# A change to a kernel

A Trainium2 kernel in raw Bass. Each change is traced through the code before it is run; then its result is given, and at the end why.

## The inputs

From the reference program:

~~~python
kernel_name = 'mk_conv_preact_d2_conv_nchw32_r4_3a4aba'
~~~

The reference program's inputs, by name, type and shape:

~~~text
x: float32 [8, 32, 128, 128]
L0_conv_weight: float32 [32, 32, 3, 3]
L0_conv_bias: float32 [32]
L1_conv_weight1: float32 [32, 32, 36]
L1_conv_weight2: float32 [32, 32, 36]
~~~

## The kernel

This version passes the check below. Parts that the changes do not touch are left out, as marked.

~~~python
from contextlib import ExitStack
import numpy as np
import concourse.bass as bass
from concourse import mybir
F32 = mybir.dt.float32
F16 = mybir.dt.float16
I32 = mybir.dt.int32
ALU = mybir.AluOpType
ACT = mybir.ActivationFunctionType
AX = mybir.AxisListType
ABSMAX = bass.bass_isa.ReduceOp.absmax
B, C, IMG = 8, 32, 128
P = 128
QUADS = 4
BLK = IMG // 2
COLS = BLK * BLK
PAD = BLK + 2
BANK = 512
ROWS = BANK // BLK
UNITS = 4
UBANKS = 2
UCOLS = UBANKS * BANK
UROWS = UBANKS * ROWS
SLOTS = 3
A_ROWS = [0, 2 * ROWS + 1, 4 * ROWS + 1, 6 * ROWS + 1, BLK]
H_ROWS = [0, ROWS + 1, 2 * ROWS + 1, 4 * ROWS + 1, 6 * ROWS + 1, BLK]
C1_BANKS = [0, 2, 4, 6, 7, 8]
C1_PARTS = len(C1_BANKS) - 1
H_PIECES = len(H_ROWS) - 1
ACT_STATS = 1
TAPS = 9
KEEP_H, KEEP_LAST_H, KEEP_Q, KEEP_A = 8, 24, 18, 22
KSIZE = 36
GN_MEMBERS = 2 * QUADS
IN_MEMBERS = QUADS
MAXV = 127.0
ROUND = 12582912.0
GN_EPS = 1e-5
IN_EPS = 1e-5
SLOPE = 0.2
WMAX_STEP = 17
ACT_SCALE = 256.0
W_SCALE = 1024.0
def disco_psi():
    h, w, cutoff, nr, nphi = 64, 64, 0.02, 6, 7
    r_max = int(np.floor(cutoff * (min(h, w) - 1)))
    iy, ix = np.meshgrid(np.arange(-r_max, r_max + 1), np.arange(-r_max, r_max + 1), indexing="ij")
    y, x = iy * (1.0 / (h - 1)), ix * (1.0 / (w - 1))
# ... lines 49 to 53 left out
    for j in range(1, nr):
        rad = np.maximum(0.0, 1.0 - np.abs(r - j * dr) / dr) * inside
        for k in range(nphi):
            d = np.abs(np.mod(phi - k * dphi + np.pi, 2.0 * np.pi) - np.pi)
            basis.append(rad * np.maximum(0.0, 1.0 - d / dphi))
    return np.stack(basis).astype(np.float32)
def shape_constants():
    p = np.arange(P)
    quad, ch = p // C, p % C
    same_group = (ch[:, None] // 2 == ch[None, :] // 2)
    same_channel = (ch[:, None] == ch[None, :])
    gn_mask = (np.arange(GN_MEMBERS)[None, :] == (quad + QUADS * (ch % 2))[:, None])
    in_mask = (np.arange(IN_MEMBERS)[None, :] == quad[:, None])
    plain, scaled = [1.0, 1.0, 1.0], [1.0, 1.0 / ACT_SCALE, 1.0 / ACT_SCALE ** 2]
    masks = np.concatenate([np.kron(gn_mask, plain), np.kron(gn_mask, scaled),
                            np.kron(in_mask, scaled), np.kron(in_mask, plain)], axis=1)
    return np.concatenate([same_group, same_channel, masks], axis=1).astype(np.float32)
def conv_block_kernel(nc, x_d, w0_d, bias_d, w12_d, const_d, out_d):
    psi = disco_psi()
    with ExitStack() as ctx:
        def sb(name, shape, dt):
            return ctx.enter_context(nc.sbuf_tensor(name, shape, dt))
        def sem(name):
            return ctx.enter_context(nc.semaphore(name))
        xs = sb("xs", [P, B * COLS], F32)
        hi = [sb(f"hi{p}", [P, PAD, PAD], F16) for p in range(2)]
        lo = [sb(f"lo{p}", [P, PAD, PAD], F16) for p in range(2)]
        wide = [sb(f"wide{p}", [P, COLS], F32) for p in range(2)]
        scaled = sb("scaled", [P, UCOLS], F32)
        kernels = scaled[0:C, :].bitcast(F16)
        k0 = kernels[:, 0:TAPS * C].rearrange("p (k o) -> p k o", o=C)
        k12 = kernels[:, TAPS * C:5 * TAPS * C].rearrange("p (v k o) -> p v k o", v=4, o=C)
        own0 = sb("own0", [P, 2, 2, C], F16)
        side0 = sb("side0", [P, 2, 2, C], F16)
        vert0 = sb("vert0", [P, 2, 2, C], F16)
        corn0 = sb("corn0", [P, 2, 2, C], F16)
        own12 = sb("own12", [P, 4, 2, 2, C], F16)
        side12 = sb("side12", [P, 4, 2, 2, C], F16)
        vert12 = sb("vert12", [P, 4, 2, 2, C], F16)
        const = sb("const", [P, 2 * P + 6 * (GN_MEMBERS + IN_MEMBERS)], F32)
        bias = sb("bias", [P, 1], F32)
# ... lines 95 to 112 left out
        STAGES = ("x", "x1", "c1", "c2")
        bn = {s: sb(f"bn_{s}", [P, UNITS * UBANKS, 6], F32) for s in STAGES[:-1]}
        bn["c2"] = sb("bn_c2_mixed", [P, 3 * ACT_STATS + 6 * UBANKS * (UNITS - ACT_STATS)], F32)
        c2_sum = sb("c2_sum", [P, ACT_STATS], F32)
        c2_square = sb("c2_square", [P, ACT_STATS], F32)
# ... lines 118 to 127 left out
        def staged(cols):
            nonlocal stage_at
            v = xs[:, stage_at:stage_at + cols]
            stage_at += cols
            return v
        w12 = staged(2 * KSIZE * C)[0:C].rearrange("p (v k o) -> p v k o", v=2, k=KSIZE)
        kern = staged(2 * TAPS * C)[0:C].rearrange("p (v k o) -> p v k o", v=2, k=TAPS)
        kern_s = staged(2 * TAPS * C)[0:C].rearrange("p (v k o) -> p v k o", v=2, k=TAPS)
        w0 = staged(TAPS * C)[0:C]
        w0_s = staged(TAPS * C)[0:C]
        ring = ctx.enter_context(nc.psum_tensor("ring", [P, SLOTS, UBANKS, BANK], F32))
        gathered_gn = ctx.enter_context(nc.psum_tensor("gathered_gn", [P, BANK], F32))
        gathered_in = ctx.enter_context(nc.psum_tensor("gathered_in", [P, BANK], F32))
        gather_ps = {s: (gathered_gn if s in ("x", "x1") else gathered_in)[:, at:at + 3 * members[s]]
                     for s, at in (("x", 0), ("x1", 0), ("c1", 0), ("c2", BANK // 2))}
        gather_w = {s: const[:, 0:P] if s in ("x", "x1") else const[:, P:2 * P] for s in STAGES}
        mask, at = {}, 2 * P
        for s in STAGES:
            mask[s] = const[:, at:at + 3 * members[s]].rearrange("p (j e) -> p j e", e=3)
            at += 3 * members[s]
        small_in = sem("small_in")
        x_in = [sem(f"x_in{par}") for par in range(2)]
        w_step = sem("w_step")
        wmax_done = sem("wmax_done")
        kernels_ready = sem("kernels_ready")
        weights_ready = sem("weights_ready")
        x_summed = sem("x_summed")
        neg_mean_done = sem("neg_mean_done")
        own_x_step = sem("own_x_step")
        gn_wide = [sem(f"gn_wide{par}") for par in range(2)]
        gn_max = sem("gn_max")
        amax_step = sem("amax_step")
        sx_done = sem("sx_done")
        q_step = sem("q_step")
        quant_known = sem("quant_known")
        stat_bn = {s: sem(f"stat_bn_{s}") for s in STAGES}
        stat_step = {s: sem(f"stat_step_{s}") for s in STAGES}
        spread_ready = {s: sem(f"spread_ready_{s}") for s in STAGES}
        gathered = {s: sem(f"gathered_{s}") for s in STAGES}
        moments_ready = {s: sem(f"moments_ready_{s}") for s in STAGES}
        pool_step = {s: sem(f"pool_step_{s}") for s in STAGES}
        centre_ready = sem("centre_ready")
        norm_ready = {s: sem(f"norm_ready_{s}") for s in STAGES}
        q_scaled = sem("q_scaled")
        q_ready = sem("q_ready")
        a_ready = sem("a_ready")
        h_norm = sem("h_norm")
        h_act = sem("h_act")
        h_ready = sem("h_ready")
        a_low = sem("a_low")
        h_low = sem("h_low")
        conv_done = [sem(f"conv{v}_done") for v in range(3)]
        x1_done = sem("x1_done")
        taken = [x1_done] + [sem(f"conv{v}_taken") for v in (1, 2)]
        c2_summed = sem("c2_summed")
        h2_norm = sem("h2_norm")
        h2_act = sem("h2_act")
        out_ready = sem("out_ready")
        stored = sem("stored")
        def hold(eng, semaphore, value):
            eng.wait_ge(semaphore, value)
            eng.nop(nofuse=True)
        def xs_cols(b, u, n=UCOLS):
            return xs[:, bass.ds(b * COLS + u * UCOLS, n)]
        def grid(ap):
            return ap.rearrange("p (r c) -> p r c", c=BLK)
        def inner(tile, u):
            return tile[:, 1 + u * UROWS:1 + (u + 1) * UROWS, 1:1 + BLK]
        def wide_u(par, u):
            return wide[par][:, u * UCOLS:(u + 1) * UCOLS]
        def rows_of(tile, r0, r1):
            return tile[:, 1 + r0:1 + r1, 1:1 + BLK]
        def wide_rows(par, r0, r1):
            return wide[par][:, r0 * BLK:r1 * BLK]
        def slot_ap(n):
            return ring[:, n % SLOTS, :, :].rearrange("p b c -> p (b c)")
        POOL_GN = [*range(2, B, 2), B - 3]
        def x_moments(par):
            return moments_x2 if par else moments["x"]
        FIRST = {1: 0, 0: 4, 2: 8}
        block = ctx.enter_context(nc.Block())
        @block.sync
        def _(sp):
            def load(b, par):
                sp.dma_start(xs_cols(b, 0, COLS), x_d[bass.ds(b, 1), :, :].rearrange("b p n -> (b p) n")
                             ).then_inc(x_in[par], 16)
            sp.dma_start(w12.rearrange("p v k o -> p (v k o)"), w12_d[:, :]).then_inc(small_in, 16)
            sp.dma_start(w0, w0_d[:, :]).then_inc(small_in, 16)
            sp.dma_start(bias[:], bias_d[:, :]).then_inc(small_in, 16)
            sp.dma_start(const[:], const_d[:, :]).then_inc(small_in, 16)
            load(0, 0)
            load(1, 1)
            with sp.Fori(0, B // 2 - 2) as i:
                for par in range(2):
                    sp.wait_ge(x_in[par], 16 * (i + 1))
                    load(2 * i + 2 + par, par)
            sp.wait_ge(kernels_ready, 1)
            for par in range(2):
                sp.wait_ge(x_in[par], 16 * (B // 2 - 1))
                load(B - 2 + par, par)
            with sp.Fori(0, B - 1) as b:
                for half in range(2):
                    sp.wait_ge(out_ready, UNITS * (b + 2) + 2 * half + 2)
                    sp.dma_start(out_d[bass.ds(b, 1), :, 2 * half * UCOLS:2 * (half + 1) * UCOLS]
                                 .rearrange("b p n -> (b p) n"),
                                 xs_cols(b, 2 * half, 2 * UCOLS)).then_inc(stored, 16)
            for u in range(UNITS):
                sp.wait_ge(out_ready, UNITS * (B + 1) + u + 1)
                sp.dma_start(out_d[B - 1, :, u * UCOLS:(u + 1) * UCOLS],
                             xs_cols(B - 1, u)).then_inc(stored, 16)
            sp.wait_ge(stored, 16 * (2 * (B - 1) + UNITS))
        @block.scalar
        def _(act):
            def assemble(kernel, own, side, vert, corn):
                k = kernel.rearrange("p (ty tx) o -> p tx ty o", ty=3)
                last = None
                for qx in range(2):
                    for qy in range(2):
                        q = slice(C * (2 * qx + qy), C * (2 * qx + qy + 1))
                        nc.scalar.copy(own[q, :, :, :], k[:, 1 - qx:3 - qx, 1 - qy:3 - qy, :])
                        dx = -1 if qx else 1
                        nc.scalar.copy(side[q, 1 - qx, :, :], k[:, 1 - dx, 1 - qy:3 - qy, :])
                        dy = -1 if qy else 1
                        last = nc.scalar.copy(vert[q, :, 1 - qy, :], k[:, 1 - qx:3 - qx, 1 - dy, :])
                        if corn is not None:
                            last = nc.scalar.copy(corn[q, 1 - qx, 1 - qy, :], k[:, 1 - dx, 1 - dy, :])
                return last
            def assemble12(v):
                return assemble(k12[:, v, :, :], own12[:, v], side12[:, v], vert12[:, v], None)
            act.wait_ge(kernels_ready, 1)
            assemble(k0, own0, side0, vert0, corn0)
            for v in range(2):
                assemble12(v)
            def gn_x(b, par):
                hold(act, norm_ready["x"], b + 1)
                hold(act, gn_max, b + 1)
                nc.scalar.activation(wide[par][:], xs_cols(b, 0, COLS), ACT.Identity,
                                     bias=gn_shift[:, bass.ds(b, 1)],
                                     scale=gn_scale[:, bass.ds(b, 1)]).then_inc(gn_wide[par], 1)
            def x_sums(b, n, par=0):
                junk = [tile[1][:, 1:1 + BLK, 1:1 + BLK] for tile in (hi, lo)]
                hold(act, x_in[par], 16 * (n + 1) if par == 0 else 16 * (B // 2))
                nc.scalar.activation(junk[0], grid(xs_cols(b, 0, COLS)), ACT.Identity, scale=-1.0 / COLS,
                                     accum_out=x_neg_mean[:, bass.ds(b, 1)]).then_inc(neg_mean_done, 1)
                hold(act, neg_mean_done, n)
                nc.scalar.activation(junk[1], grid(xs_cols(b, 0, COLS)), ACT.Square, bias=x_neg_mean[:, bass.ds(b, 1)],
                                     accum_out=x_square[:, bass.ds(b, 1)]).then_inc(x_summed, 1)
# ... lines 275 to 283 left out
            def quant_affine(b, par, u):
                if u or not isinstance(b, int) or b:
                    hold(act, q_ready, UNITS * b + u)
                nc.scalar.activation(scaled[:], xs_cols(b, u), ACT.Identity,
                                     bias=q_shift[:, bass.ds(b, 1)],
                                     scale=q_scale[:, bass.ds(b, 1)]).then_inc(q_scaled, 1)
            def take1(t, par, n):
                k0, k1 = C1_BANKS[n:n + 2]
                act.wait_ge(conv_done[1], C1_PARTS * t + n + 1)
                bank = k0 % UBANKS
                nc.scalar.copy(wide_rows(par, k0 * ROWS, k1 * ROWS),
                               ring[:, (FIRST[1] + k0 // UBANKS) % SLOTS, bank:bank + k1 - k0, :]
                               .rearrange("p b c -> p (b c)")).then_inc(taken[1], 1)
            def take2(t, par, u):
                act.wait_ge(conv_done[2], UNITS * t + u + 1)
                slot = slot_ap(FIRST[2] + u)
                if u >= ACT_STATS:
                    nc.scalar.copy(wide_u(par, u), slot).then_inc(taken[2], 1)
                    return
                nc.scalar.activation(wide_u(par, u), slot, ACT.Identity, accum_out=c2_sum[:, u:u + 1]
                                     ).then_inc(c2_summed, 1)
                hold(act, c2_summed, ACT_STATS * t + u + 1)
                nc.scalar.activation(slot, slot, ACT.Square, bias=c2_sum[:, u:u + 1], scale=-float(UCOLS),
                                     accum_out=c2_square[:, u:u + 1]).then_inc(taken[2], 1)
            def split_x1(b, par, n):
                r0, r1 = A_ROWS[n:n + 2]
                if n == 0:
                    hold(act, norm_ready["x1"], b + 1)
                hold(act, out_ready, UNITS * b + (r1 - 1) // UROWS + 1)
                x1 = xs[:, bass.ds(b * COLS + r0 * BLK, (r1 - r0) * BLK)]
                nc.scalar.activation(wide_rows(par, r0, r1), x1, ACT.Identity,
                                     bias=shift["x1"][:], scale=scale["x1"][:])
                nc.scalar.activation(rows_of(hi[par], r0, r1), grid(x1), ACT.Identity,
                                     bias=shift["x1"][:], scale=scale["x1"][:]).then_inc(a_ready, 1)
            def norm_h(t, par, n):
                if n == 0:
                    hold(act, norm_ready["c1"], t + 1)
                rows = wide_rows(par, *H_ROWS[n:n + 2])
                nc.scalar.activation(rows, rows, ACT.Identity,
                                     bias=shift["c1"][:], scale=scale["c1"][:]).then_inc(h_norm, 1)
            def high_h(t, par, n):
                r0, r1 = H_ROWS[n:n + 2]
                act.wait_ge(h_act, H_PIECES * t + n + 1)
                nc.scalar.copy(rows_of(hi[par], r0, r1), grid(wide_rows(par, r0, r1))).then_inc(h_ready, 1)
            def norm_h2(t, par, u):
                if u == 0:
                    hold(act, norm_ready["c2"], t + 1)
                nc.scalar.activation(wide_u(par, u), wide_u(par, u), ACT.Identity,
                                     bias=shift["c2"][:], scale=scale["c2"][:]).then_inc(h2_norm, 1)
            def period(t, par, before=True, now=True, after=True):
                other = 1 - par
                if before:
                    norm_h(t - 1, other, 4)
                    high_h(t - 1, other, 3)
                if after:
                    quant_affine(t + 1, other, 0)
                if before:
                    take2(t - 1, other, 0)
                    high_h(t - 1, other, 4)
                    take2(t - 1, other, 1)
                if now:
                    split_x1(t, par, 0)
                if before:
                    take2(t - 1, other, 2)
                if now:
                    split_x1(t, par, 1)
                if before:
                    take2(t - 1, other, 3)
                if now:
                    split_x1(t, par, 2)
                    split_x1(t, par, 3)
                if after:
                    quant_affine(t + 1, other, 1)
                if now:
                    take1(t, par, 0)
                if before:
                    norm_h2(t - 1, other, 0)
                if after:
                    quant_affine(t + 1, other, 2)
                if now:
                    take1(t, par, 1)
                if before:
                    norm_h2(t - 1, other, 1)
                if after:
                    quant_affine(t + 1, other, 3)
                if before:
                    norm_h2(t - 1, other, 2)
                if now:
                    for u in range(2, 5):
                        take1(t, par, u)
                    norm_h(t, par, 0)
                    norm_h(t, par, 1)
                    high_h(t, par, 0)
                    norm_h(t, par, 2)
                    high_h(t, par, 1)
                if before:
                    norm_h2(t - 1, other, 3)
                if now:
                    high_h(t, par, 2)
                    norm_h(t, par, 3)
            act.wait_ge(quant_known, 1)
            act.wait_ge(weights_ready, 1)
            period(-1, 1, before=False, now=False)
            period(0, 0, before=False)
            with act.Fori(0, B // 2 - 1) as i:
                period(2 * i + 1, 1)
                period(2 * i + 2, 0)
            period(B - 1, 1, after=False)
            period(B, 0, now=False, after=False)
        @block.gpsimd
        def _(pool):
            pool.wait_ge(w_step, WMAX_STEP)
            nc.gpsimd.partition_all_reduce(wmax_all[:], wmax[:], P, ABSMAX).then_inc(wmax_done, 1)
            def normalise(s, b, source, eps, mean_unit, scale_ap, shift_ap, offset=None):
                hold(pool, moments_ready[s], b + 1)
                nc.gpsimd.tensor_scalar(var_eps[s][:], source[:, 1:2], 1.0, eps, ALU.mult, ALU.add
# ... lines 400 to 423 left out
            def norm_x1(b):
                normalise("x1", b, moments["x1"], GN_EPS / ACT_SCALE ** 2, ACT_SCALE, scale["x1"][:], shift["x1"][:],
                          offset=bias[:])
            def norm_c(v, t):
                normalise(f"c{v}", t, moments[f"c{v}"], in_eps[:, v - 1:v], ACT_SCALE if v == 1 else 1.0,
                          scale[f"c{v}"][:], shift[f"c{v}"][:])
            def period(t, par, before=True, now=True, after=True):
                if before:
                    norm_c(1, t - 1)
                if now:
                    norm_x1(t)
                if before:
                    norm_c(2, t - 1)
# ... lines 437 to 444 left out
        def _(dve):
            steps = [0]
            def w_link(ins):
                steps[0] += 1
                ins.then_inc(w_step, 1)
                dve.wait_ge(w_step, steps[0])
            for p in range(2):
# ... lines 452 to 500 left out
            def bn_unit(s, b, u, src):
                for h in range(UBANKS):
                    ins = nc.vector.bn_stats(bn[s][:, u * UBANKS + h, :], src(h))
                if u == UNITS - 1:
                    ins.then_inc(stat_bn[s], 1)
            def spread_stats(s, b):
                hold(dve, stat_bn[s], b + 1)
                ins = nc.vector.bn_aggr(own_stat[s][:, 1:3], bn[s][:])
                ins.then_inc(stat_step[s], 1)
                if s == "x1":
                    dve.wait_ge(stat_step[s], 2 * b + 1)
# ... lines 512 to 519 left out
            def group_moments(s, b):
                hold(dve, gathered[s], b + 1)
                nc.vector.bn_aggr(moments[s][:], gather_ps[s]).then_inc(moments_ready[s], 1)
            def x_stats(b, par, i):
                hold(dve, x_in[par], 16 * (i + 1))
                for u in range(UNITS):
                    bn_unit("x", b, u, lambda h: xs[:, bass.ds(b * COLS + u * UCOLS + h * BANK, BANK)])
            def x_spread(b, bn_count):
                hold(dve, stat_bn["x"], bn_count)
                x_members(b, nc.vector.bn_aggr(own_stat["x"][:, 1:3], bn["x"][:]))
            def x_spread_sums(b, n):
                hold(dve, x_summed, n)
                nc.vector.tensor_scalar(own_stat["x"][:, 1:2], x_neg_mean[:, bass.ds(b, 1)], -1.0, None, ALU.mult)
                x_members(b, nc.vector.tensor_scalar(own_stat["x"][:, 2:3], x_square[:, bass.ds(b, 1)], 1.0 / COLS,
                                                     None, ALU.mult))
            def x_members(b, last):
                last.then_inc(own_x_step, 1)
                dve.wait_ge(own_x_step, b + 1)
                nc.vector.tensor_tensor(spread["x"][:], mask["x"],
                                        own_stat["x"][:].unsqueeze(1).to_broadcast([P, GN_MEMBERS, 3]),
                                        ALU.mult).then_inc(spread_ready["x"], 1)
            def x_group(b, par, first=False):
                hold(dve, gathered["x"], b + 1)
                if not first:
                    hold(dve, norm_ready["x"], b - 1)
                nc.vector.bn_aggr(x_moments(par)[:], gather_ps["x"]).then_inc(moments_ready["x"], 1)
            def x_max(b, par, n):
                dve.wait_ge(gn_wide[par], n)
                nc.vector.tensor_reduce(amax[:, bass.ds(b, 1)], wide[par][:], AX.X, ALU.max,
                                        apply_absolute_value=True).then_inc(gn_max, 1)
            nc.vector.memset(amax[:], 0.0).then_inc(gn_max, 1)
            dve.wait_ge(gn_max, 1)
            nc.vector.memset(amax1[:], 0.0).then_inc(gn_max, 1)
            for b in range(2):
                x_stats(b, b, 0)
                x_spread(b, b + 1)
                x_group(b, b, first=True)
            with dve.Fori(0, B // 2 - 2) as i:
                x_stats(2 * i + 3, 1, i + 1)
# ... lines 559 to 577 left out
            dve.wait_ge(q_step, 1)
            nc.vector.tensor_scalar(dequant[:], dequant[:], 1.0 / (MAXV * MAXV), None, ALU.mult)
            nc.vector.tensor_scalar(qmul[:], sx_inv[:], MAXV, None, ALU.mult).then_inc(q_step, 1)
            dve.wait_ge(q_step, 2)
            nc.vector.tensor_scalar(q_scale[:], gn_scale[:], qmul[:], None, ALU.mult).then_inc(out_ready, 2 * UNITS)
            nc.vector.tensor_scalar(q_shift[:], gn_shift[:], qmul[:], None, ALU.mult).then_inc(quant_known, 1)
            def quantise(b, par, u):
                if u == 0 and (not isinstance(b, int) or b >= 2):
                    dve.wait_ge(conv_done[2], UNITS * (b - 1))
                dve.wait_ge(q_scaled, UNITS * b + u + 1)
                nc.vector.tensor_scalar(inner(hi[par], u), grid(scaled[:]), ROUND, -ROUND,
                                        ALU.add, ALU.add).then_inc(q_ready, 1)
            def x1_unit(b, u):
                dve.wait_ge(conv_done[0], UNITS * b + u + 1)
                nc.vector.scalar_tensor_tensor(xs_cols(b, u), slot_ap(FIRST[0] + u), dequant[:], xs_cols(b, u),
                                               ALU.mult, ALU.add).then_inc(x1_done, 1)
            def x1_stats(b, u):
                hold(dve, x1_done, UNITS * b + u + 1)
                bn_unit("x1", b, u, lambda h: xs[:, bass.ds(b * COLS + u * UCOLS + h * BANK, BANK)])
            def low_part(ready, low, rows, b, par, n):
                r0, r1 = rows[n:n + 2]
                dve.wait_ge(ready, (len(rows) - 1) * b + n + 1)
                nc.vector.tensor_tensor(rows_of(lo[par], r0, r1), grid(wide_rows(par, r0, r1)),
                                        rows_of(hi[par], r0, r1), ALU.subtract).then_inc(low, 1)
            def conv1_stats(t, par, n):
                hold(dve, taken[1], C1_PARTS * t + n + 1)
                for k in range(*C1_BANKS[n:n + 2]):
                    ins = nc.vector.bn_stats(bn["c1"][:, k, :], wide_rows(par, k * ROWS, (k + 1) * ROWS))
                if n == C1_PARTS - 1:
                    ins.then_inc(stat_bn["c1"], 1)
            def conv2_stats(t, par, u):
                hold(dve, taken[2], UNITS * t + u + 1)
                if u < ACT_STATS:
                    nc.vector.tensor_scalar(bn["c2"][:, 3 * u + 1:3 * u + 2], c2_sum[:, u:u + 1], 1.0 / UCOLS, None,
                                            ALU.mult)
                    nc.vector.tensor_scalar(bn["c2"][:, 3 * u + 2:3 * u + 3], c2_square[:, u:u + 1],
                                            1.0 / UCOLS ** 2, None, ALU.mult)
                    return
                for k in range(u * UBANKS, (u + 1) * UBANKS):
                    at = 3 * ACT_STATS + 6 * (k - ACT_STATS * UBANKS)
                    ins = nc.vector.bn_stats(bn["c2"][:, at:at + 6], wide_rows(par, k * ROWS, (k + 1) * ROWS))
                if u == UNITS - 1:
                    ins.then_inc(stat_bn["c2"], 1)
            def leaky(src, done):
                nc.vector.scalar_tensor_tensor(src, src, SLOPE, src, ALU.mult, ALU.max).then_inc(done, 1)
            def leaky_h(t, par, n):
                dve.wait_ge(h_norm, H_PIECES * t + n + 1)
                leaky(wide_rows(par, *H_ROWS[n:n + 2]), h_act)
            def leaky_out(t, par, u):
                dve.wait_ge(h2_norm, UNITS * t + u + 1)
                leaky(wide_u(par, u), h2_act)
            def output(t, par, u):
                dve.wait_ge(h2_act, UNITS * t + u + 1)
                nc.vector.scalar_tensor_tensor(xs_cols(t, u), wide_u(par, u), bias[:], xs_cols(t, u),
                                               ALU.add, ALU.add).then_inc(out_ready, 1)
            def period(t, par, before=True, now=True, after=True):
                other = 1 - par
                if after:
# ... lines 636 to 638 left out
                if now:
                    low_part(a_ready, a_low, A_ROWS, t, par, 2)
                if before:
                    group_moments("c2", t - 1)
                if now:
                    low_part(a_ready, a_low, A_ROWS, t, par, 3)
                if after:
                    quantise(t + 1, other, 1)
# ... lines 647 to 677 left out
                if now:
                    low_part(h_ready, h_low, H_ROWS, t, par, 0)
                    leaky_h(t, par, 2)
                    low_part(h_ready, h_low, H_ROWS, t, par, 1)
                if after:
                    x1_stats(t + 1, 1)
                if now:
                    low_part(h_ready, h_low, H_ROWS, t, par, 2)
                    leaky_h(t, par, 3)
                if after:
                    x1_unit(t + 1, 3)
                    x1_stats(t + 1, 2)
                if now:
                    low_part(h_ready, h_low, H_ROWS, t, par, 3)
                if after:
                    x1_stats(t + 1, 3)
                if now:
                    conv2_stats(t, par, 0)
                if after:
                    spread_stats("x1", t + 1)
                if now:
                    leaky_h(t, par, 4)
                if after:
                    group_moments("x1", t + 1)
                if before:
                    leaky_out(t - 1, other, 2)
                if now:
                    low_part(h_ready, h_low, H_ROWS, t, par, 4)
                if before:
                    leaky_out(t - 1, other, 3)
                    output(t - 1, other, 2)
                if after:
                    low_part(a_ready, a_low, A_ROWS, t + 1, other, 0)
                if now:
                    conv2_stats(t, par, 1)
                if before:
                    output(t - 1, other, 3)
                if now:
                    conv2_stats(t, par, 2)
                if after:
                    low_part(a_ready, a_low, A_ROWS, t + 1, other, 1)
                if now:
                    conv2_stats(t, par, 3)
            period(-1, 1, before=False, now=False)
            period(0, 0, before=False)
            with dve.Fori(0, B // 2 - 1) as i:
                period(2 * i + 1, 1)
                period(2 * i + 2, 0)
            period(B - 1, 1, after=False)
            period(B, 0, now=False, after=False)
        @block.tensor
        def _(pe):
            def gather(s, b):
                pe.wait_ge(spread_ready[s], b + 1)
                nc.tensor.matmul(gather_ps[s], gather_w[s], spread[s][:].rearrange("p j e -> p (j e)"),
                                 start=True, stop=True).then_inc(gathered[s], 1)
            def keep_clock(v, b, n):
                wait_slot(v, b, 0)
                for _ in range(n):
                    nc.tensor.matmul(ring[:, FIRST[v] % SLOTS, 0, :], own12[:, 0].rearrange("p x y o -> p (x y o)"),
                                     own12[:].rearrange("p v x y o -> p (v x y o)"), start=True, stop=True)
            def conv_bank(dst, k, parts, corners):
                r = k * ROWS
                def window(tile, dy, dx):
                    return tile[:, 1 + dy + r:1 + dy + r + ROWS, 1 + dx:1 + dx + BLK]
                def out(a, n):
                    return dst[a:a + n, :].rearrange("p (r c) -> p r c", c=BLK)
                own_parts = [(tile, own) for tile, own, _, _ in parts]
                for n, (tile, own) in enumerate(own_parts if corners is not None else own_parts[:-1]):
                    nc.tensor.matmul(out(0, P), own.rearrange("p x y o -> p (x y o)"), window(tile, 0, 0),
                                     start=(n == 0), stop=False)
                for tile, _, side, _ in parts:
                    for px in range(2):
                        nc.tensor.matmul(out(64 * px, 64), side[:, px].rearrange("p y o -> p (y o)"),
                                         window(tile, 0, 1 if px else -1), start=False, stop=False)
                last_tile = parts[-1][0]
                for tile, _, _, vert in parts:
                    for px in range(2):
                        for py in range(2):
                            nc.tensor.matmul(out(C * (2 * px + py), C), vert[:, px, py, :],
                                             window(tile, 1 if py else -1, 0), start=False, stop=False)
                if corners is not None:
                    for px in range(2):
                        for py in range(2):
                            ins = nc.tensor.matmul(out(C * (2 * px + py), C), corners[:, px, py, :],
                                                   window(last_tile, 1 if py else -1, 1 if px else -1),
                                                   start=False, stop=True)
                else:
                    tile, own = own_parts[-1]
                    ins = nc.tensor.matmul(out(0, P), own.rearrange("p x y o -> p (x y o)"), window(tile, 0, 0),
                                           start=False, stop=True)
                return ins
            def wait_slot(v, b, u):
                t = b - 1 if v == 0 else b
                n = FIRST[v] + u - SLOTS
                if n < 0:
                    if not isinstance(t, int) or t >= 1:
                        pe.wait_ge(taken[2], UNITS * (t - 1) + UNITS + n + 1)
                elif n < FIRST[0]:
                    if not isinstance(t, int) or t >= 0:
                        pe.wait_ge(taken[1], C1_PARTS * t + C1_BANKS.index((n + 1) * UBANKS))
                elif n < FIRST[2]:
                    if isinstance(t, int) and t == B - 1:
                        pe.wait_ge(taken[1], C1_PARTS * (t + 1))
                    else:
                        pe.wait_ge(taken[0], UNITS * (t + 1) + n - FIRST[0] + 1)
                else:
                    pe.wait_ge(taken[2], UNITS * t + n - FIRST[2] + 1)
            def conv_half(v, b, par, u, h):
                if h == 0:
                    wait_slot(v, b, u)
                dst = ring[:, (FIRST[v] + u) % SLOTS, h, :]
                k = u * UBANKS + h
                if v == 0:
                    pe.wait_ge(q_ready, UNITS * b + min(u + 1 + h, UNITS))
                    ins = conv_bank(dst, k, [(hi[par], own0[:], side0[:], vert0[:])], corn0[:])
                else:
                    low, rows = (a_low, A_ROWS) if v == 1 else (h_low, H_ROWS)
                    below = min((k + 1) * ROWS, BLK - 1)
                    pe.wait_ge(low, (len(rows) - 1) * b + next(n for n in range(1, len(rows)) if rows[n] > below))
                    c = v - 1
                    ins = conv_bank(dst, k, [(hi[par], own12[:, c], side12[:, c], vert12[:, c]),
                                             (hi[par], own12[:, 2 + c], side12[:, 2 + c], vert12[:, 2 + c]),
                                             (lo[par], own12[:, c], side12[:, c], vert12[:, c])], None)
                if (k + 1 in C1_BANKS) if v == 1 else h == UBANKS - 1:
                    ins.then_inc(conv_done[v], 1)
            def period(t, par, before=True, now=True, after=True):
                other = 1 - par
                if now:
                    for k in range(0, 3):
                        conv_half(1, t, par, *divmod(k, UBANKS))
                if before:
                    gather("c2", t - 1)
                if now:
                    for k in range(3, 8):
                        conv_half(1, t, par, *divmod(k, UBANKS))
                if after:
                    for k in range(0, 3):
                        conv_half(0, t + 1, other, *divmod(k, UBANKS))
                if now:
                    gather("c1", t)
                if after:
                    for k in range(3, 8):
                        conv_half(0, t + 1, other, *divmod(k, UBANKS))
                if now:
                    keep_clock(2, t, KEEP_H if after else KEEP_LAST_H)
                    for k in range(0, 5):
                        conv_half(2, t, par, *divmod(k, UBANKS))
                if after:
                    gather("x1", t + 1)
                if now:
                    for k in range(5, 8):
                        conv_half(2, t, par, *divmod(k, UBANKS))
            with pe.Fori(0, B) as b:
                gather("x", b)
            pe.wait_ge(weights_ready, 1)
            pe.wait_ge(amax_step, 1)
            keep_clock(0, 0, KEEP_Q)
            period(-1, 1, before=False, now=False)
            pe.wait_ge(taken[0], UNITS)
            keep_clock(1, 0, KEEP_A)
            period(0, 0, before=False)
            with pe.Fori(0, B // 2 - 1) as i:
                period(2 * i + 1, 1)
                period(2 * i + 2, 0)
            period(B - 1, 1, after=False)
            period(B, 0, now=False, after=False)
def to_blocks(a):
    b = a.shape[0]
    return a.reshape(b, C, BLK, 2, BLK, 2).transpose(0, 5, 3, 1, 2, 4).reshape(b, P, COLS)
def from_blocks(a):
    b = a.shape[0]
    return a.reshape(b, 2, 2, C, BLK, BLK).transpose(0, 3, 4, 2, 5, 1).reshape(b, C, IMG, IMG)
def kernel(x, L0_conv_weight, L0_conv_bias, L1_conv_weight1, L1_conv_weight2):
    import concourse.bacc as bacc
    from concourse.bass_utils import run_bass_kernel_spmd
    def four(a):
        return np.ascontiguousarray(np.tile(a.reshape(C, -1), (QUADS, 1)))
    w0 = np.asarray(L0_conv_weight).transpose(1, 2, 3, 0)[:, ::-1, ::-1, :]
    w12 = np.stack([np.asarray(L1_conv_weight1), np.asarray(L1_conv_weight2)]).transpose(2, 0, 3, 1)
    arrays = {
        "x_dram": np.ascontiguousarray(to_blocks(np.asarray(x))),
        "w0_dram": np.ascontiguousarray(w0.reshape(C, -1)),
        "bias_dram": four(np.asarray(L0_conv_bias)),
        "w12_dram": np.ascontiguousarray(w12.reshape(C, -1)),
        "const_dram": shape_constants(),
    }
    nc = bacc.Bacc("TRN2", target_bir_lowering=False, num_devices=1)
    ins = [nc.dram_tensor(n, a.shape, mybir.dt.from_np(a.dtype), kind="ExternalInput").ap()
           for n, a in arrays.items()]
    out = nc.dram_tensor("out_dram", (B, P, COLS), F32, kind="ExternalOutput").ap()
    conv_block_kernel(nc, *ins, out)
    r = run_bass_kernel_spmd(nc, [arrays], core_ids=[0])
    return from_blocks(r.results[0]["out_dram"])
~~~

## The check

Each version is built for the chip and then run in the instruction-level simulator with its race detector on. The run must end, and the outputs must be finite and agree with the reference within bounds. A version can fail by a data race, a semaphore race, a deadlock, NaN or inf, wrong values, a read of memory that it has not written, or a refusal by the build. The simulator fills memory that was never written with NaN and refuses most reads of bytes that still belong to an earlier tile.

## Change 1, to the kernel above

~~~diff
--- before.py
+++ after.py
@@ -177,6 +177,7 @@
         a_low = sem("a_low")
         h_low = sem("h_low")
         conv_done = [sem(f"conv{v}_done") for v in range(3)]
+        crossed = {v: sem(f"crossed{v}") for v in (1, 2)}
         x1_done = sem("x1_done")
         taken = [x1_done] + [sem(f"conv{v}_taken") for v in (1, 2)]
         c2_summed = sem("c2_summed")
@@ -736,36 +737,48 @@
                 for _ in range(n):
                     nc.tensor.matmul(ring[:, FIRST[v] % SLOTS, 0, :], own12[:, 0].rearrange("p x y o -> p (x y o)"),
                                      own12[:].rearrange("p v x y o -> p (v x y o)"), start=True, stop=True)
-            def conv_bank(dst, k, parts, corners):
+            def window(tile, k, dy, dx, q0=0, n=P):
                 r = k * ROWS
-                def window(tile, dy, dx):
-                    return tile[:, 1 + dy + r:1 + dy + r + ROWS, 1 + dx:1 + dx + BLK]
-                def out(a, n):
-                    return dst[a:a + n, :].rearrange("p (r c) -> p r c", c=BLK)
-                own_parts = [(tile, own) for tile, own, _, _ in parts]
-                for n, (tile, own) in enumerate(own_parts if corners is not None else own_parts[:-1]):
-                    nc.tensor.matmul(out(0, P), own.rearrange("p x y o -> p (x y o)"), window(tile, 0, 0),
-                                     start=(n == 0), stop=False)
-                for tile, _, side, _ in parts:
-                    for px in range(2):
-                        nc.tensor.matmul(out(64 * px, 64), side[:, px].rearrange("p y o -> p (y o)"),
-                                         window(tile, 0, 1 if px else -1), start=False, stop=False)
-                last_tile = parts[-1][0]
-                for tile, _, _, vert in parts:
+                return tile[q0:q0 + n, 1 + dy + r:1 + dy + r + ROWS, 1 + dx:1 + dx + BLK]
+            def bank_out(u, v, h, a, n):
+                return ring[a:a + n, (FIRST[v] + u) % SLOTS, h, :].rearrange("p (r c) -> p r c", c=BLK)
+            def own_banks(v, u, parts, start, stop):
+                for h in range(UBANKS):
+                    for n, (tile, own) in enumerate(parts):
+                        ins = nc.tensor.matmul(bank_out(u, v, h, 0, P), own.rearrange("p x y o -> p (x y o)"),
+                                               window(tile, u * UBANKS + h, 0, 0), start=start and n == 0,
+                                               stop=stop and n == len(parts) - 1)
+                return ins
+            def cross_rows(v, u, c, par, hs, start, stop):
+                hv = 1 - hs
+                terms = [(hi[par], c), (hi[par], 2 + c), (lo[par], c)]
+                for n, (tile, w) in enumerate(terms):
+                    first, last = start and n == 0, stop and n == len(terms) - 1
                     for px in range(2):
                         for py in range(2):
-                            nc.tensor.matmul(out(C * (2 * px + py), C), vert[:, px, py, :],
-                                             window(tile, 1 if py else -1, 0), start=False, stop=False)
-                if corners is not None:
+                            q0 = 64 * (1 - px)
+                            nc.tensor.matmul(bank_out(u, v, hs, C * (2 * px + py), C),
+                                             side12[q0:q0 + 64, w, px, py, :],
+                                             window(tile, u * UBANKS + hs, 0, 1 if px else -1, q0, 64),
+                                             start=first, stop=last)
                     for px in range(2):
                         for py in range(2):
-                            ins = nc.tensor.matmul(out(C * (2 * px + py), C), corners[:, px, py, :],
-                                                   window(last_tile, 1 if py else -1, 1 if px else -1),
-                                                   start=False, stop=True)
-                else:
-                    tile, own = own_parts[-1]
-                    ins = nc.tensor.matmul(out(0, P), own.rearrange("p x y o -> p (x y o)"), window(tile, 0, 0),
-                                           start=False, stop=True)
+                            q0 = 64 * px
+                            ins = nc.tensor.matmul(bank_out(u, v, hv, C * (2 * px + py), C),
+                                                   vert12[q0:q0 + 64, w, px, py, :],
+                                                   window(tile, u * UBANKS + hv, 1 if py else -1, 0, q0, 64),
+                                                   start=first, stop=last)
+                return ins
+            def cross_columns(u, par):
+                for h in range(UBANKS):
+                    k = u * UBANKS + h
+                    for part in range(3):
+                        for px in range(2):
+                            for py in range(2):
+                                dx, dy = (1 if px else -1), (1 if py else -1)
+                                w, dy, dx = ((side0, 0, dx), (vert0, dy, 0), (corn0, dy, dx))[part]
+                                ins = nc.tensor.matmul(bank_out(u, 0, h, C * (2 * px + py), C), w[:, px, py, :],
+                                                       window(hi[par], k, dy, dx), start=False, stop=part == 2)
                 return ins
             def wait_slot(v, b, u):
                 t = b - 1 if v == 0 else b
@@ -783,51 +796,50 @@
                         pe.wait_ge(taken[0], UNITS * (t + 1) + n - FIRST[0] + 1)
                 else:
                     pe.wait_ge(taken[2], UNITS * t + n - FIRST[2] + 1)
-            def conv_half(v, b, par, u, h):
-                if h == 0:
-                    wait_slot(v, b, u)
-                dst = ring[:, (FIRST[v] + u) % SLOTS, h, :]
-                k = u * UBANKS + h
+            def conv_unit(v, b, par, u):
+                wait_slot(v, b, u)
                 if v == 0:
-                    pe.wait_ge(q_ready, UNITS * b + min(u + 1 + h, UNITS))
-                    ins = conv_bank(dst, k, [(hi[par], own0[:], side0[:], vert0[:])], corn0[:])
-                else:
-                    low, rows = (a_low, A_ROWS) if v == 1 else (h_low, H_ROWS)
-                    below = min((k + 1) * ROWS, BLK - 1)
-                    pe.wait_ge(low, (len(rows) - 1) * b + next(n for n in range(1, len(rows)) if rows[n] > below))
-                    c = v - 1
-                    ins = conv_bank(dst, k, [(hi[par], own12[:, c], side12[:, c], vert12[:, c]),
-                                             (hi[par], own12[:, 2 + c], side12[:, 2 + c], vert12[:, 2 + c]),
-                                             (lo[par], own12[:, c], side12[:, c], vert12[:, c])], None)
-                if (k + 1 in C1_BANKS) if v == 1 else h == UBANKS - 1:
-                    ins.then_inc(conv_done[v], 1)
+                    pe.wait_ge(q_ready, UNITS * b + min(u + 2, UNITS))
+                    own_banks(0, u, [(hi[par], own0[:])], True, False)
+                    cross_columns(u, par).then_inc(conv_done[0], 1)
+                    return
+                low, rows = (a_low, A_ROWS) if v == 1 else (h_low, H_ROWS)
+                below = min((u + 1) * UROWS, BLK - 1)
+                pe.wait_ge(low, (len(rows) - 1) * b + next(n for n in range(1, len(rows)) if rows[n] > below))
+                pe.nop(nofuse=True)
+                c = v - 1
+                cross_rows(v, u, c, par, 0, True, False).then_inc(crossed[v], 1)
+                own_banks(v, u, [(hi[par], own12[:, c]), (hi[par], own12[:, 2 + c]), (lo[par], own12[:, c])],
+                          False, False)
+                pe.wait_ge(crossed[v], UNITS * b + u + 1)
+                pe.nop(nofuse=True)
+                parts_done = sum(u * UBANKS < k <= (u + 1) * UBANKS for k in C1_BANKS) if v == 1 else 1
+                cross_rows(v, u, c, par, 1, False, True).then_inc(conv_done[v], parts_done)
             def period(t, par, before=True, now=True, after=True):
                 other = 1 - par
                 if now:
-                    for k in range(0, 3):
-                        conv_half(1, t, par, *divmod(k, UBANKS))
+                    conv_unit(1, t, par, 0)
                 if before:
                     gather("c2", t - 1)
                 if now:
-                    for k in range(3, 8):
-                        conv_half(1, t, par, *divmod(k, UBANKS))
-                if after:
-                    for k in range(0, 3):
-                        conv_half(0, t + 1, other, *divmod(k, UBANKS))
+                    for u in range(1, UNITS):
+                        conv_unit(1, t, par, u)
+                if after:
+                    conv_unit(0, t + 1, other, 0)
                 if now:
                     gather("c1", t)
                 if after:
-                    for k in range(3, 8):
-                        conv_half(0, t + 1, other, *divmod(k, UBANKS))
+                    for u in range(1, UNITS):
+                        conv_unit(0, t + 1, other, u)
                 if now:
                     keep_clock(2, t, KEEP_H if after else KEEP_LAST_H)
-                    for k in range(0, 5):
-                        conv_half(2, t, par, *divmod(k, UBANKS))
+                    for u in range(0, 2):
+                        conv_unit(2, t, par, u)
                 if after:
                     gather("x1", t + 1)
                 if now:
-                    for k in range(5, 8):
-                        conv_half(2, t, par, *divmod(k, UBANKS))
+                    for u in range(2, UNITS):
+                        conv_unit(2, t, par, u)
             with pe.Fori(0, B) as b:
                 gather("x", b)
             pe.wait_ge(weights_ready, 1)
~~~

### Trace

1. Hunks in order.
 - New semaphores `crossed[1]` and `crossed[2]`.
 - `conv_bank` is replaced by `window`, `bank_out`, `own_banks`, `cross_rows` and `cross_columns`. They touch `ring` banks, `hi`/`lo`, `own*`, `side*`, `vert*` and `corn0`.
 - `conv_half` becomes `conv_unit`. It touches the `q_ready`, `a_low`, `h_low`, `crossed` and `conv_done` waits and increments.
 - The PE `period` now issues by unit, and the gathers sit at unit boundaries.

2. Do the half-height operands lose terms? `assemble` writes `side[q, 1 - qx, :, :]`, so side for `px` is nonzero only where qx = 1-px, at partitions 64*(1-px) onward. `cross_rows` uses `q0 = 64 * (1 - px)`, which matches.
 `vert[q, :, 1 - qy, :]` is written for both px from both qx, so `q0 = 64 * px` drops the rows with qx != px. The dropped weight is `k[:, 1 + px - qx, 1 - dy, :]`. With qx != px its tx is 0 or 2, and its ty = 1-dy is 0 or 2, so it is a corner tap.
 `disco_psi` has r_max = int(0.02*63) = 1. A corner lies at 1.414/63 = 0.0224, above cutoff 0.02, and the basis is multiplied by `inside`. The definition of `inside` is among the left-out lines. The old code, however, passed `None` for the conv 1 and 2 corners, so the shifted-both-ways corner taps were already omitted in a passing kernel. The same four taps are the ones dropped here, so no value changes.

3. Are all terms still summed once? For bank 0 of a unit, `cross_rows(..., 0, ...)` gives side (3 terms), `own_banks` gives 3 terms, and `cross_rows(..., 1, ...)` gives vert with hv = 0 (3 terms). Bank 1 gets vert first, then own, then side. That is the old set for each bank.
 For v = 0, own comes first with start, then `cross_columns` adds side, vert and corner. Splitting side0 by py into two 32-column products is the same sum, since its layout is [px, py, o]. The windows are (0,dx), (dy,0) and (dy,dx), as before.

4. Could a start flag erase another partial sum? In the first `cross_rows`, each n = 0 matmul has `start=first` and writes 32 partitions at 32*(2px+py). The Trainium skill's PSUM page says such a flag clears the bits of the bank over only the 32-partition quadrants written. Four starts cover four distinct quadrants of each bank, and each covers all 512 columns. Terms 1 and 2 then add, own adds on all 128 partitions with start False, and the second cross adds. No later start lands in the bank within the unit. For v = 0, `start and n == 0` fires once per bank before anything else is there.

5. Do two row tiles meet in one bank and quadrant? First cross, hs = 0:
 - side px=0 uses rows 64..127 into bank 0, quadrants 0,1;
 - side px=1 uses rows 0..63 into bank 0, quadrants 2,3;
 - vert px=0 uses rows 0..63 into bank 1, quadrants 0,1;
 - vert px=1 uses rows 64..127 into bank 1, quadrants 2,3.
 Every bank x quadrant has one row tile through all three terms. The skill's PSUM page reports the error as measured for different row tiles in the same bank x quadrant, though a vendor sentence there speaks of a bank as a whole. That leaves a small residual doubt about how strictly the check treats bank 0 being shared by two row tiles in different quadrants.

6. The second cross swaps the row tile: bank 0 quadrants 0,1 now take rows 0..63. It is preceded by `pe.wait_ge(crossed[v], UNITS * b + u + 1)` and a nop. `crossed` is raised on the last matmul of the first cross. The TensorE page says matmuls start and complete in program order, so the last increment covers the earlier ones. Between the crosses run full 128-row own matmuls. They occupy both row halves, so neither half tile is disjoint from them and array order applies.
 The next unit starts in another slot, so its first cross touches other banks. The slot is reused three units later, behind `wait_slot`.

7. `crossed` counts: one increment per unit. b=0,u=0 waits 1; b=3,u=2 waits 15; b=7,u=3 waits 32. Increments before those waits are 1, 15 and 32. Only PE raises them, so no foreign increment can satisfy them.

8. `conv_done[1]`: C1_BANKS = [0,2,4,6,7,8]. parts_done is u0: {2}=1, u1: {4}=1, u2: {6}=1, u3: {7,8}=2, a total of 5 = C1_PARTS. `take1` part 3 waits 5t+4 and is released at 5t+5, after both banks are complete. `conv_done[0]` and `conv_done[2]` rise by one per unit, 4 per image, as before.

9. Input waits. v=1: below = 16, 32, 48, 63 against A_ROWS 0,17,33,49,64 gives n = 1,2,3,4. The last window row of unit 0 (k=1, dy=+1) is row 16, inside piece 0. v=2 against H_ROWS 0,9,17,33,49,64 gives n = 2,3,4,5. v=0 waits q_ready 4b+2, +3, +4, +4. Each covers the row below the unit.

10. Can the moved gathers deadlock? Conv1 unit 0 needs a_low 4t+1 (previous DVE period) and taken[2] 4(t-1)+2, then gather c2 runs. The old order also needed k=2 first, so the new one demands less.
 Conv1 unit 3 needs taken[1] 5t+1, fed by unit 0 through `take1(…,0)`.
 Before gather c1, only conv0 unit 0 runs: q_ready 4b+2 and taken[1] 5t+2. The old order also needed unit 1's slot.
 Before gather x1, conv2 units 0 and 1 run. They need h_low 5t+3 and taken[0] 4(t+1)+3, the `x1_unit(t + 1, 2)` that precedes the printed unit 3. DVE reaches `conv2_stats(t, par, 0)` before `spread_stats("x1", …)`. That needs only conv2 unit 0 and ACT's `take2`, and unit 0 is already issued. ACT then does `take2` 1 before `split_x1`, and unit 1 also precedes the gather. Units 2 and 3 follow with h_low +4 and +5. Unit 3 needs taken[2] 4t+1, already coming. No cycle appears. Some DVE period lines are left out, but for no gather did the largest PE wait before it on `a_low`, `h_low`, `q_ready` or `taken` become larger than the old one.

11. First and last trips: period(-1) runs conv0 of image 0 and gather x1, with wait_slot skipped for t = -1. Period(7) with after=False runs conv1, gather c2, gather c1, keep_clock and conv2, with taken[1] 5*8 = 40 as before. `keep_clock` writes full height into the slot's bank 0 and reads only `own12`. The next start clears it.

12. Operand legality: stationary [64, 32] at partition 0 or 64, moving 64 partitions at the same start, and output at 0/32/64/96. The starts match the tile-position rule. Both operands are fp16, and the output is 512 fp32, one bank. `side12` and `vert12` are the same buffers as before, read in narrower slices.

13. Weighing: arithmetic, flags, counts and order all close. The riskiest new access is the second cross into a bank x quadrant written from the other row half, closed by the `crossed[v]` wait. The forecast is a pass, with the residual doubt on how row-tiled writes sharing a bank are judged.

Verdict before the run: it passes the check (chance of passing: 77 in 100).

### Result

The version passed the check. It also gave the right result on a Trainium2 chip.

## Why change 1 passed

A near version failed with a data race:

~~~text
PsumBankConflict: PSUM bank conflict (core 0): PE WRITE(ring) and the earlier PE WRITE(ring) both use PSUM bank 1, partitions 0-31, and nothing orders them: the earlier instruction is PE instruction #174 and engine PE is only synchronized with PE instructions through #131. PSUM collision: two Tensor Engine matmuls from different row tiles (stationary operands at SBUF partitions 0 and 64, tiling mode 64x32) write the same PSUM bank quadrant (partitions 0-31 and 0-31) without ordering. The PE array runs different row tiles of one tiling mode concurrently; on trn2 this is NRT error 1004 (PSUM_COLLISION) at 4 or more fp32 columns per matmul and silently wrong sums at 1-2 columns.
[cut]
~~~

From that version to this one:

~~~diff
--- before.py
+++ after.py
@@ -178,4 +178,5 @@
         h_low = sem("h_low")
         conv_done = [sem(f"conv{v}_done") for v in range(3)]
+        crossed = {v: sem(f"crossed{v}") for v in (1, 2)}
         x1_done = sem("x1_done")
         taken = [x1_done] + [sem(f"conv{v}_taken") for v in (1, 2)]
@@ -808,7 +809,9 @@
                 pe.nop(nofuse=True)
                 c = v - 1
-                cross_rows(v, u, c, par, 0, True, False)
+                cross_rows(v, u, c, par, 0, True, False).then_inc(crossed[v], 1)
                 own_banks(v, u, [(hi[par], own12[:, c]), (hi[par], own12[:, 2 + c]), (lo[par], own12[:, c])],
                           False, False)
+                pe.wait_ge(crossed[v], UNITS * b + u + 1)
+                pe.nop(nofuse=True)
                 parts_done = sum(u * UBANKS < k <= (u + 1) * UBANKS for k in C1_BANKS) if v == 1 else 1
                 cross_rows(v, u, c, par, 1, False, True).then_inc(conv_done[v], parts_done)
~~~

The weak place is the second `cross_rows(v, u, c, par, 1, False, True)`. In the first cross, bank 1 partitions 0-31 are written by `vert12` with stationary rows from partition 0. In the second cross, the same quadrant is written by `side12` with rows from partition 64.

The rule comes from the message and the PSUM page: matmuls from different row tiles of one tiling mode must not write one bank quadrant unordered. Within one cross, each bank quadrant sees a single row tile, so within a unit only the swap between crosses needs ordering. `.then_inc(crossed[v], 1)` on the last matmul of the first cross and `pe.wait_ge(crossed[v], UNITS * b + u + 1)` supply it. The TensorE page has matmuls complete in program order, so that last increment covers the whole cross.

The near version lacks those two, the declaration of `crossed` and the `pe.nop(nofuse=True)` after the wait, and differs in nothing else. Its message names bank 1, partitions 0-31, and stationary operands at partitions 0 and 64 in mode 64x32. That is likely this pair in unit 0, since the message gives instruction ids but no source lines. `own_banks` ran between the crosses there too and did not order them for the checker. The kernel before the change used stationary operands on all 128 partitions, so it had no second row tile. The near version on a chip: not run.

The trace in hindsight. The forecast was right. Steps 5 and 6 decided it: they found the row tile swap and closed it with the `crossed[v]` wait.

Step 6's "neither half tile is disjoint from them and array order applies" does not order the two crosses under the check: the near version kept the same `own_banks` between the crosses and was still refused, so in this kernel it is the wait that orders them.

Step 11 is false in "wait_slot skipped for t = -1": units 0 to 2 skip it (n = 1, 2, 3), but unit 3 has n = 4 and waits for `taken[0]` to reach 1.

Step 2 leaned on unseen `inside`, then on the passing kernel's omission of the same corner weights. The check's pass settles step 5's doubt for this kernel, and on the chip too row tiles in different quadrants of one bank gave the right result.

To carry over. When full-height matmuls are split into row tiles, list the stationary start partition for every write of one tiling mode to each PSUM bank quadrant, and where it changes look for a wait on a completion semaphore or an explicit drain, not merely full-height matmuls in between.
